# A change to a kernel

A Trainium2 kernel in raw Bass. Each change is traced through the code before it is run; then its result is given, and at the end why.

## The inputs

The reference program's inputs, by name, type and shape:

~~~text
L0_attn_x: float32 [8, 512, 128]
L0_attn_wq: float32 [128, 128]
L0_attn_wk: float32 [128, 128]
L0_attn_wv: float32 [128, 128]
L0_attn_wo: float32 [128, 128]
L0_ffn_Wg: float32 [8, 128]
L0_ffn_W1: float32 [8, 352, 128]
L0_ffn_W2: float32 [8, 128, 352]
L0_ffn_W3: float32 [8, 352, 128]
L1_attn_Wq: float32 [128, 128]
L1_attn_Wk: float32 [128, 128]
L1_attn_Wv: float32 [128, 128]
L1_attn_lambda_params: float32 [4]
L1_attn_g1: float32 [128]
L1_attn_g2: float32 [8]
L1_attn_g3: float32 [128]
L1_attn_W1: float32 [128, 128]
L1_attn_W2: float32 [128, 128]
L1_ffn_router_w: float32 [160, 128]
L1_ffn_expert_bias: float32 [160]
L1_ffn_w_gate: float32 [160, 64, 128]
L1_ffn_w_down: float32 [160, 128, 64]
L1_ffn_w_gate_shared: float32 [64, 128]
L1_ffn_w_down_shared: float32 [128, 64]
~~~

## The kernel

This version passes the check below. Parts that the changes do not touch are left out, as marked.

~~~python
import concourse.bass as bass
from concourse import mybir
from contextlib import ExitStack
import numpy as np
F32 = mybir.dt.float32
BF16 = mybir.dt.bfloat16
I32, U32 = mybir.dt.int32, mybir.dt.uint32
ALU = mybir.AluOpType
ACT = mybir.ActivationFunctionType
AX = mybir.AxisListType
P = 128
D = 128
NB = 8
L = 512
T = L // P
H = 16
HD = D // H
HA = HD + 1
E0, HID0 = 8, 352
U0 = E0 * HID0 // P
E1, INTER = 160, 64
TOPK1 = 8
LAG = 2
RH = 3
TILES = E1 + NB * L * TOPK1 // P
Q = 4
GROUPS = 2 * -(-TILES // (2 * Q * NB))
# ... lines 28 to 33 stand in the diff
LAMBDA_INIT = 0.8 - 0.6 * float(np.exp(-0.3 * 0))
SCALE1 = 1.0 / float(np.sqrt(D // 2))
PER_BATCH = dict(
    xn0_ready=1, xn0T_ps=1, xn0T_ready=1, lg0_ps=1, e0_in=1, e0_ready=1, cw0_ready=1, cw0T_ps=1, cw0T_ready=1,
    rot_ready=1, s_rot_ready=1,
    qkv0_ps=T, rope_ready=T, v0_ready=T, qk0_ready=T, qkT0_ps=T, qkT0_ready=T, qm_ready=T, sc_ps=4 * T, at_ready=4 * T,
    av_ps=T, o0_ready=T, state_read=T - 1, state_ready=T - 1, oT_ps=T, oT_ready=T, sT0_ps=1, sT0_ready=1,
    gT0_ready=1, pT0_ready=1, p0_ps=1, x1_ready=1, xn1_ready=1, xn1T_ps=1, xn1T_ready=1, lg1_ps=1,
    lg1a_ready=1, lg1b_ready=1, probs_ready=1, chosen_ready=1, rank_ps=1, ranka_read=1, rankb_read=1, run_ready=1,
    places_ready=1, idx_ready=1,
    g_ps=U0, up_ps=U0, b_ps=U0, silu_ready=U0, hu_ready=U0, hw_ready=U0, down_done=U0 - 1, acc_done=1,
    xg_ready=1, qkv1_ps=T, mn1_ready=T, mx1_ready=T, ex1_ready=T, v1_ready=T, k1_ready=T, prod1_ready=T, a1_ready=T,
    a1T_ps=T, a1T_ready=1, h1_ps=1, gl_ready=1, o1_ps=1, s1_ready=1, sg_ps=1, sg_ready=1, sh_ps=1, sh_ready=1,
    xt_ps=GROUPS, xt_ready=GROUPS, gt_ps=GROUPS, gt_ready=GROUPS, ht_ps=GROUPS, ht_ready=GROUPS, y_ps=GROUPS, y_ready=GROUPS,
    idxc_ready=1, w8_ready=2 * T, sum_ready=2, g1_ready=2, out_ready=2, gathered_used=2 * T,
    rsq_in=3 + 0, rsq_ready=3 + 0, rsq1_in=2 * T, rsq1_ready=2 * T,
    x_loaded=16, xr_loaded=16, x1_stored=16, xn1T_stored=16, pp_stored=16, scattered=16 * T * TOPK1,
    xin_loaded=16, s1_stored=16, sh_stored=16, rows0_loaded=16 * GROUPS // 2,
    rows1_loaded=16 * GROUPS // 2, y_stored=16 * GROUPS,
    ppf_loaded=16 * 2 * T, x1f_loaded=32, s1f_loaded=32, shf_loaded=32, gath0=16 * TOPK1 * T, gath1=16 * TOPK1 * T,
    out_stored=32,
    dve_link=0, dve_link2=0, dve_link3=0, pool_link=1, pool_link3=2 * T,
)
LINKS = dict(dve_link=105, dve_link2=41, dve_link3=124)
class Seen:
    def __init__(self, sems):
        self.sems, self.count, self.reg, self.first = sems, {n: 0 for n in sems}, None, 0
        self.readers = {}
    def value(self, name, count):
        if self.reg is None:
            return count
        return (self.reg - self.first) * self.sems[name][1] + count
    def next(self, name, by=1):
        self.count[name] += by
# ... lines 68 to 76 left out
    def loop(self, reg, first):
        self.reg, self.first, self.entry = reg, first, dict(self.count)
    def loop_end(self, trips):
        for n, (_, per) in self.sems.items():
            got = self.count[n] - self.entry[n]
            assert got in (0, per), f"{n}: {got} events in the loop's body, {per} declared"
# ... lines 83 to 109 left out
for i, (at, used) in enumerate(((2, 4), (3, 5), (5, 7), (6, 8), (8, 10), (9, 11), (11, 13), (12, None))):
    ENDS.setdefault(at, []).append(("gather", i))
    if used:
        ENDS.setdefault(used, []).append(("weigh", i))
    if i < T:
        ENDS.setdefault(used + 1, []).append(("load_pp", T + i))
ENDS[8].append(("end_sum", 0))
LATE_END = {("weigh", 7), ("load_s1", 1), ("end_sum", 1), ("end_out", 1), ("store_out", 1)}
ENDING = {"load_pp", "load_rest", "load_s1", "gather", "weigh", "end_sum", "end_out", "store_out", "idxc"}
for at, names in ENDS.items():
    STEPS1.setdefault(at, []).extend(names)
def kind(name, t):
    if name in RES:
        return "res"
    if name in ENDING:
        return "late_end" if (name, t) in LATE_END else "end"
    return "late" if (name, t) in LATE else "pre"
def beside(table, u, want):
    for s in table.get(u, []):
        name, t = s if isinstance(s, tuple) else (s, 0)
        if kind(name, t) in want:
            yield name, t
def build(nc, a, out):
    ctx = ExitStack()
    with ctx:
        def sb(name, shape, dt=F32):
            return ctx.enter_context(nc.sbuf_tensor(name, shape, dt))
        def dram(name, shape, dt=F32):
            return nc.dram_tensor(name, shape, dt, kind="Internal").ap()
        w1_0, w3_0 = sb("w1_0", [P, U0 * P]), sb("w3_0", [P, U0 * P])
        w2_0 = sb("w2_0", [P, U0, D])
        wg_1 = sb("wg_1", [P, E1 * INTER])
        wd_1 = sb("wd_1", [P, E1 // 2 * D])
        wgs, wds = sb("wgs", [P, INTER]), sb("wds", [INTER, D])
        wqkv0, wo0, wr0 = sb("wqkv0", [P, 3 * D]), sb("wo0", [P, D]), sb("wr0", [P, E0])
        wqkv1, wf1, wf2, wr1 = sb("wqkv1", [P, 3 * D]), sb("wf1", [P, D]), sb("wf2", [P, D]), sb("wr1", [P, E1])
        bias1, g1c, g2r, g3r, lam = sb("bias1", [P, E1]), sb("g1c", [P, 1]), sb("g2r", [P, HD]), sb("g3r", [P, D]), sb("lam", [P, 4])
        ident, identb = sb("ident", [P, P]), sb("identb", [P, P], BF16)
        before, onesb = sb("before", [P, P], BF16), sb("onesb", [P, P], BF16)
        cosr, sinr = sb("cosr", [P, T, HD]), sb("sinr", [P, T, HD])
# ... lines 150 to 155 stand in the diff
        mx0, l0, e0, sm0 = sb("mx0", [P, T]), sb("l0", [P, T, E0]), sb("e0", [P, T, E0]), sb("sm0", [P, T])
        sc0, m80, sr0 = sb("sc0", [P, T, 14]), sb("m80", [P, T, 8]), sb("sr0", [P, T, 14])
        cwf0, cwr0, cwp0 = sb("cwf0", [P, T, E0]), sb("cwr0", [P, T, E0]), sb("cwp0", [P, T, 3, E0], BF16)
        cw0Tn, cw0T = sb("cw0Tn", [3 * E0, L], BF16), sb("cw0T", [3 * E0, L], BF16)
        rA, rB, rr, qk, vaug = sb("rA", [P, 2 * D]), sb("rB", [P, 2 * D]), sb("rr", [P, 2 * D]), sb("qk", [P, 2 * D]), sb("vaug", [P, H, HA])
        qkT, qm, att = sb("qkT", [P, 2 * P]), sb("qm", [P, 4, P]), sb("att", [P, 4, 4 * P])
        attf = att[:].rearrange("p g c -> p (g c)")
        dn, rc, o0, oT = sb("dn", [P, H]), sb("rc", [P, H]), sb("o0", [P, H, HD]), sb("oT", [P, L])
        state, stmp = sb("state", [P, H * HA]), sb("stmp", [P, H * HA])
        sT0n, sT0, gT, pT = sb("sT0n", [P, L]), sb("sT0", [P, L]), sb("gT", [P, L]), sb("pT", [P, L])
        hs, hw = sb("hs", [P, 2, L]), sb("hw", [P, RH, L])
        xr, x1n, xn1, xn1Tn = sb("xr", [P, T, D]), sb("x1n", [P, T, D]), sb("xn1", [P, T, D]), sb("xn1Tn", [P, L])
        ms1, r1, r1all, s8, s8all = sb("ms1", [P, T]), sb("r1", [P, T]), sb("r1all", [P, NB, T]), sb("s8", [P, T]), sb("s8all", [P, NB, T])
        pp = sb("pp", [P, 2, T, E1])
        place, pr = pp[:, 0, :, :], pp[:, 1, :, :]
        m8, p8 = sb("m8", [P, T, 8]), sb("p8", [P, T, 8])
        idxy = sb("idxy", [P, NB + 1, T * 8], U32)
        idx = sb("idx", [P, T * 8], U32)
        pr2 = attf[:, 0:T * E1].rearrange("p (t e) -> p t e", t=T)
        chosen = attf[:, T * E1:T * E1 * 3 // 2].bitcast(BF16).rearrange("p (t e) -> p t e", t=T)
        run, runn = sb("run", [P, E1]), sb("runn", [P, E1])
        pages, pagesn, new = sb("pages", [P, E1]), sb("pagesn", [P, E1]), sb("new", [P, E1])
        pagesi, ones1 = sb("pagesi", [P, E1], I32), sb("ones1", [P, E1])
        given = sb("given", [P, E1])
        shift, shiftn, dshift = sb("shift", [P, E1]), sb("shiftn", [P, E1]), sb("dshift", [P, E1])
        limit, base, scr = sb("limit", [P, E1]), sb("base", [P, E1]), sb("scr", [P, E1])
        cj, ej, hj, parj = sb("cj", [P, JB]), sb("ej", [P, JB]), sb("hj", [P, JB]), sb("parj", [P, JB])
        hji, tabi = sb("hji", [P, JB], I32), sb("tabi", [P, 2, JB], I32)
        w2f = w2_0[:].rearrange("p u d -> p (u d)")
        half_of = qm[:].rearrange("p a b -> p (a b)")
        tabs = [w2f[0:1, 2048:2560].bitcast(I32), w3_0[0:1, 2048:2560].bitcast(I32)]
        xin, xgT, r1c = sb("xin", [P, L]), xn0, sb("r1c", [P, T])
        xgT = xn0[:].rearrange("p t d -> p (t d)")
        coef, lw = sb("coef", [P, HD]), sb("lw", [P, 4])
        mn1, mxq1, ex1, qk1, v1, qc1 = rA, rB, rr, qk, sb("v1", [P, D]), sb("qc1", [P, D])
        prodA = attf[:, 0:HD * D].rearrange("p (e d h) -> p e d h", e=HD, d=HD)
        prodB = attf[:, HD * D:2 * HD * D].rearrange("p (h d e) -> p h d e", h=H, d=HD)
        kv1, at1, sq1, ss1, rd1, a1 = sb("kv1", [P, HD, HD]), sb("at1", [P, H, HD]), sb("sq1", [P, H, HD]), sb("ss1", [P, H]), sb("rd1", [P, 1]), sb("a1", [P, H, HD])
        a1b, a1T, gl, s1b, sg, shb = xn1, oT, sT0, x1n, pT, xr
        idxc, s8c = sb("idxc", [P, 2, T * 8], U32), sb("s8c", [P, 2, T])
        xg = w1_0[:, 0:2 * Q * D].rearrange("p (r q d) -> p r q d", r=2, q=Q)
        h1d = w1_0[:, 2 * Q * D:3 * Q * D].rearrange("p (q s i) -> p q s i", q=Q, s=2)
        xgTt, hT, ys = xn0T, xn0Tn, hs
        y8 = w2f[:, 0:2048].rearrange("p (r k d) -> p r k d", r=2, k=8)
        terms = hw[:].rearrange("p a b -> p (a b)")[:, 0:TOPK1 * E1].rearrange("p (k e) -> p k e", e=E1)
        w8, g1 = sb("w8", [P, T, 8]), w1_0[:, 2048:2560]
        acc = w1_0[:, 1536:2048].rearrange("p (t d) -> p t d", t=T)
        x1f, s1f, shf, outs = (w3_0[:, i * T * D:(i + 1) * T * D].rearrange("p (t d) -> p t d", t=T) for i in range(4))
        rows = dram("rows", (NJ * P, D))
        y_d = dram("y_rows", (NG * Q * P, D))
        tab_d = dram("tile_table", (2, JB * P), I32)
        x1_d, s1_d, sh_d = dram("x1_d", (NB, P, T, D)), dram("s1_d", (NB, P, T, D)), dram("sh_d", (NB, P, T, D))
        xn1T_d, pp_d = dram("xn1T_d", (NB, P, L)), dram("pp_d", (NB, P, 2, T, E1))
        ps = {n: ctx.enter_context(nc.psum_tensor(n, [P, 512], F32)) for n in ("G0", "G1", "B", "V", "ACC", "U", "X0", "X1")}
        G, B, V = [ps["G0"], ps["G1"]], ps["B"], ps["V"]
# ... lines 211 to 217 stand in the diff
                 (causal, "causal"), (headm, "headm"), (blockd, "blockd"), (wo0, "wo0"), (sel0, "sel0"),
                 (wqkv1, "wqkv1"), (wf1, "wf1"), (wf2, "wf2"), (wr1, "wr1"), (bias1, "bias1"), (g1c, "g1c"),
                 (g2r, "g2r"), (g3r, "g3r"), (lam, "lam"), (before, "before"), (onesb, "onesb"), (jcol, "jcol"), (hid, "hid")]
        x_v = a["x"].rearrange("(b t p) d -> b p t d", b=NB, p=P)
        out_v = out.rearrange("(b t p) d -> b p t d", b=NB, p=P)
        block = ctx.enter_context(nc.Block())
        def layer0(seen, fori, f0):
            f0(-1, False, {"pre"})
            f0(0, True, {"pre"})
            f0(1, True, {"res", "pre"})
            f0(2, True, {"res", "pre"})
            with fori(3, NB - 1) as g:
                seen.loop(g, 3)
                f0(g, True, {"res", "pre"})
                seen.loop_end(NB - 4)
            f0(NB - 1, True, {"res"})
            f0(NB, False, {"res"})
        def layer1_passes(seen, fori, f):
            f(0, {"pre"})
            with fori(1, FIRST_END) as b:
                seen.loop(b, 1)
                f(b, {"pre", "late"})
                seen.loop_end(FIRST_END - 1)
            f(FIRST_END, {"pre", "late", "end"})
            with fori(FIRST_END + 1, NB) as b:
                seen.loop(b, FIRST_END + 1)
                f(b, {"pre", "late", "end", "late_end"})
                seen.loop_end(NB - FIRST_END - 1)
        def ended(b, half):
            return (b - FIRST_END) * 2 + half
        def done(eng, name, n):
            if not (isinstance(n, int) and n < 0):
                eng.wait_ge(sem[name], n + 1)
        def settled(eng, seen, name, by=1):
            if seen.count[name]:
                eng.wait_ge(sem[name], seen.value(name, seen.count[name]))
            seen.next(name, by)
        @block.sync
        def _(sp):
            seen = Seen(sems)
            def load(dst, src, name):
                sp.dma_start(dst, src).then_inc(sem[name], 16)
            load(xs[:], x_v[0], "x_loaded")
            load(xr[:], x_v[0], "xr_loaded")
            for t, n in small:
                sp.dma_start(t[:], a[n]).then_inc(loaded["small"], 16)
# ... lines 264 to 272 stand in the diff
                if "res" in want:
                    sp.wait_ge(*seen.next("x1_ready"))
                    load(x1_d[b - 1], x1n[:], "x1_stored")
                    if not (isinstance(b, int) and b >= NB):
                        load(xr[:], x_v[b], "xr_loaded")
                if "pre" in want:
                    sp.wait_ge(*seen.next("xn0_ready"))
                    if more_x:
                        load(xs[:], x_v[b + 2], "x_loaded")
                if "res" in want:
                    sp.wait_ge(*seen.next("xn1T_ready"))
# ... lines 284 to 289 stand in the diff
            f0(2, True, {"res", "pre"})
            with sp.Fori(3, NB - 2) as g:
                seen.loop(g, 3)
                f0(g, True, {"res", "pre"})
                seen.loop_end(NB - 5)
            f0(NB - 2, True, {"res", "pre"}, more_x=False)
            f0(NB - 1, True, {"res"})
            f0(NB, False, {"res"})
            sp.wait_ge(once["tab_ready"], 1)
            sp.dma_start(tab_d.rearrange("f (k p) -> p f k", p=P), tabi[:], allow_slow_non_contiguous=True).then_inc(once["tab_out"], 16)
            sp.wait_ge(once["tab_out"], 16)
            for f in range(2):
# ... lines 302 to 308 stand in the diff
            rows_v = rows.rearrange("(g q p) d -> g p q d", q=Q, p=P)
            def load_rows(n, par):
                done(sp, "xt_ps", n - 2)
                load(xg[:, par, :, :], rows_v[n], f"rows{par}_loaded")
            y_v = y_d.rearrange("(g q p) d -> g p q d", q=Q, p=P)
            def store_y(n, par):
                done(sp, "y_ready", n)
                sp.dma_start(y_v[n], ys[:, par, :].rearrange("p (q d) -> p q d", q=Q)).then_inc(once[f"yst{par}"], 16)
            LAGY = 5
            def s_load_pp(i, b):
                if seen.count["ppf_loaded"] >= 16 * T:
                    sp.wait_ge(*seen.next("w8_ready"))
                seen.next("ppf_loaded", 16)
                load(pp[:, :, i % T, :], pp_d[ended(b, i // T)][:, :, i % T, :], "ppf_loaded")
            def s_load_rest(half, b):
                load(x1f, x1_d[ended(b, half)], "x1f_loaded")
                load(shf, sh_d[ended(b, half)], "shf_loaded")
            def s_load_s1(half, b):
                sp.wait_ge(sem["s1_stored"], (ended(b, half) + 1) * 16)
                load(s1f, s1_d[ended(b, half)], "s1f_loaded")
            def s_store_out(half, b):
                sp.wait_ge(*seen.next("out_ready"))
                load(out_v[ended(b, half)], outs, "out_stored")
            steps = {n[2:]: f for n, f in locals().items() if n.startswith("s_")}
            def ends(b, u, want):
                for name, i in beside(STEPS1, u, want):
                    if name in steps:
                        steps[name](i, b - 1 if (name, i) in LATE_END else b)
            def layer1(b, want):
                for u in range(GROUPS):
                    n = b * GROUPS + u
                    if u == 0:
                        settled(sp, seen, "xg_ready")
                        settled(sp, seen, "sg_ps")
                        load(xin[:], xn1T_d[b], "xin_loaded")
                    load_rows(n, u % 2)
                    if not (isinstance(b, int) and n < LAGY):
                        store_y(n - LAGY, (u - LAGY) % 2)
                    if u == 6:
                        sp.wait_ge(*seen.next("sh_ready"))
                        load(sh_d[b], shb[:], "sh_stored")
                    if u == 4 and "late" in want:
                        sp.wait_ge(*seen.next("s1_ready"))
                        load(s1_d[b - 1], s1b[:], "s1_stored")
                    ends(b, u, want)
            layer1_passes(seen, sp.Fori, layer1)
            for n in range(NG - LAGY, NG):
                store_y(n, n % 2)
            sp.wait_ge(*seen.next("s1_ready"))
# ... lines 358 to 360 left out
            sp.wait_ge(sem["out_stored"], 16 * NB)
            sp.wait_ge(sem["sh_stored"], 16 * NB)
            for par in range(2):
                sp.wait_ge(once[f"yst{par}"], 16 * NG // 2)
        @block.tensor
        def _(pe):
# ... lines 367 to 460 left out
            def s_router1(t):
# ... lines 462 to 464 left out
                for t in range(T):
                    bank = (X0, V)[t // 2]
                    last = nc.tensor.matmul(bank[:, (t % 2) * E1:(t % 2 + 1) * E1], xn1Tn[:, t * P:(t + 1) * P], wr1[:],
# ... lines 468 to 470 left out
            def s_rank(t):
# ... lines 472 to 474 left out
                for t in range(T):
                    o = (X0, X1)[t // 2][:, (t % 2) * E1:(t % 2 + 1) * E1]
# ... lines 477 to 479 left out
                for t in range(T):
                    last = nc.tensor.matmul(V[:, 0:E1], onesb[:], chosen[:, t, :], start=(t == 0), stop=(t == T - 1))
# ... lines 482 to 520 left out
            def others(table, u, want):
                for name, t in beside(table, u, want):
                    if name in steps:
                        steps[name](t)
            def f0(b, units, want):
                if isinstance(b, int) and b == 0:
                    pe.wait_ge(loaded["f0"], 48)
                if units:
                    pe.wait_ge(*seen.next("rot_ready"))
                for s in range(4 * (U0 + LAG)):
                    u, part = divmod(s, 4)
                    if units and u < U0 and part == 0:
# ... lines 533 to 537 left out
                    if units and u < U0 and part == 1:
# ... lines 539 to 543 left out
                    if units and u < U0 and part == 2:
# ... lines 545 to 549 left out
                    if units and u >= LAG and part == 3:
# ... lines 551 to 556 left out
                    others(STEPS, s, want)
                if units:
                    seen.readers["ACC"] = ["gT0_ready"]
            pe.wait_ge(loaded["small"], 16 * len(small))
            pe.wait_ge(once["const_ready"], 1)
            layer0(seen, pe.Fori, f0)
            pe.wait_ge(once["half_in"], 1)
            for bank in ("X0", "X1", "V"):
                reuse(bank)
            for k in range(JB):
                last = nc.tensor.matmul(X0[:, k * P:(k + 1) * P], parj[:, k:k + 1].broadcast_to([P, P]), ident[:], start=True, stop=True)
            last.then_inc(once["half_ps"], 1)
            pe.wait_ge(once["half_ready"], 1)
            pe.wait_ge(loaded["w1"], 64)
            pe.wait_ge(loaded["tab"], 32)
            pe.wait_ge(once["phase2"], 1)
            def columns(field, n, high):
                _, at = nc.values_load_multi_w_load_instructions(
                    tabs[field][:, bass.ds(n * Q, Q)], engines=[mybir.EngineType.PE], min_val=0, max_val=high,
                    skip_runtime_bounds_check_because="the table's experts are held below E1")
                return at
            def group(n, b, u, stages):
                def has(k):
                    return k in stages and not (isinstance(b, int) and b == 0 and u < k)
                if has(0):
                    pe.wait_ge(sem[f"rows{u % 2}_loaded"], (b * (GROUPS // 2) + u // 2 + 1) * 16)
                    done(pe, "xt_ready", n - 1)
                    for q in range(Q):
                        last = nc.tensor.transpose(G[0][:, q * P:(q + 1) * P], xg[:, u % 2, q, :], ident[:])
                    last.then_inc(sem["xt_ps"], 1)
                if has(1):
                    done(pe, "xt_ready", n - 1)
                    done(pe, "gt_ready", n - 2)
                    at = columns(0, n - 1, (E1 - 1) * INTER)
                    for q in range(Q):
                        last = nc.tensor.matmul(B[:, q * INTER:(q + 1) * INTER], xgTt[:, q * P:(q + 1) * P],
                                                wg_1[:, bass.ds(at[q], INTER)], start=True, stop=True)
                    last.then_inc(sem["gt_ps"], 1)
                if has(2):
                    done(pe, "gt_ready", n - 2)
                    done(pe, "ht_ready", n - 3)
                    for q in range(Q):
                        last = nc.tensor.transpose(V[:, q * P:(q + 1) * P], h1d[:, q, :, :].rearrange("p a i -> p (a i)"), ident[:])
                    last.then_inc(sem["ht_ps"], 1)
                if has(3):
                    done(pe, "ht_ready", n - 3)
                    done(pe, "y_ready", n - 4)
                    at = columns(1, n - 3, (E1 // 2 - 1) * D)
                    for q in range(Q):
                        last = nc.tensor.matmul(ACC[:, q * P:(q + 1) * P], hT[:, q * P:(q + 1) * P],
                                                wd_1[:, bass.ds(at[q], D)], start=True, stop=True)
                    last.then_inc(sem["y_ps"], 1)
            def layer1(b, want):
                for u in range(GROUPS):
                    group(b * GROUPS + u, b, u, {0, 1, 2, 3})
                    others(STEPS1, u, want)
# ... lines 613 to 619 left out
        def _(act):
# ... lines 621 to 631 left out
            def s_cw0T_copy(t):
                copy(cw0Tn[:], X1[:, :].bitcast(BF16)[0:3 * E0, 0:L], "cw0T_ps", "cw0T_ready")
# ... lines 634 to 676 left out
            def others(table, u, want):
                for name, t in beside(table, u, want):
                    if name in steps:
                        steps[name](t)
            def f0(b, units, want):
                for s in range(4 * U0):
                    u, part = divmod(s, 4)
                    if units and part == (1 if s > 4 else 1):
# ... lines 685 to 688 left out
                    others(STEPS, s, want)
                if units:
                    seen.next("hw_ready", 2)
            act.wait_ge(once["coef_in"], 2)
            nc.scalar.activation(lw[:, 2:4], lw[:, 0:2], ACT.Exp).then_inc(once["coef_exp"], 1)
            layer0(seen, act.Fori, f0)
            def group(n, b, u, stages):
                def has(k):
                    return k in stages and not (isinstance(b, int) and b == 0 and u < k)
# ... lines 698 to 701 left out
                if has(1):
                    done(act, "gt_ps", n - 1)
                    done(act, "ht_ps", n - 2)
                    nc.scalar.activation(h1d[:], B[:, 0:Q * INTER].rearrange("p (q i) -> p q i", q=Q).unsqueeze(2)
                                         .broadcast_to([P, Q, 2, INTER]), ACT.Silu).then_inc(sem["gt_ready"], 1)
                if has(3):
                    done(act, "y_ps", n - 3)
                    par = (u - 3) % 2 if u < 10 ** 6 else (n - 3) % 2
                    if not (isinstance(b, int) and b == 0 and u < 5):
                        k = (b * (GROUPS // 2) + (u - 3) // 2) if u < 10 ** 6 else (n - 3) // 2
                        act.wait_ge(once[f"yst{par}"], k * 16)
                    nc.scalar.activation(ys[:, par, :], ACC[:, :], ACT.Copy).then_inc(sem["y_ready"], 1)
            def layer1(b, want):
                for u in range(GROUPS):
                    group(b * GROUPS + u, b, u, {0, 1, 3})
                    others(STEPS1, u, want)
            act.wait_ge(once["phase2"], 1)
            layer1_passes(seen, act.Fori, layer1)
            for k in range(1, 4):
                group(NG - 1 + k, NB, 10 ** 6, {1, 3} if k == 1 else {3})
            for last in ({"late"}, {"late_end"}):
                for u in range(GROUPS):
                    others(STEPS1, u, last)
        @block.gpsimd
        def _(pool):
            seen = Seen(sems)
            def rsqrt(v, name="rsq"):
                pool.wait_ge(*seen.next(name + "_in"))
                nc.gpsimd.tensor_tensor(v, v, neg_half[:, 0:v.shape[1]], ALU.pow).then_inc(sem[name + "_ready"], 1)
            def waited(name):
                if seen.count[name]:
                    pool.wait_ge(sem[name], seen.value(name, seen.count[name]))
                seen.next(name)
                nc.gpsimd.tensor_tensor(ppause[:], neg_half[:, 0:1], neg_half[:, 0:1], ALU.mult).then_inc(sem[name], 1)
            def s_norm0a(t):
                rsqrt(rs[:])
            def s_res_add(t):
                rsqrt(rs[:])
            def s_res_norm(t):
                rsqrt(r1[:])
            def s_scatter(t):
                pool.wait_ge(*seen.next("idx_ready"))
                waited("pool_link")
                for t in range(T):
                    for k in range(TOPK1):
                        pool.indirect_dma_start(rows, bass.IndirectOffsetOnAxis(ap=idx[:, t * 8 + k:t * 8 + k + 1], axis=0), xn1[:, t, :], None)\
                            .then_inc(sem["scattered"], 16)
            step_of = [0]
            def s_gather(i):
# ... lines 751 to 757 stand in the diff
                if c > 0 or seen.reg is not None:
                    pool.wait_ge(sem["gathered_used"], seen.value("gathered_used", c))
                seen.next("gathered_used")
                waited("pool_link3")
                t = i % T
                for k in range(TOPK1):
                    pool.indirect_dma_start(y8[:, i % 2, k, :], None, y_d, bass.IndirectOffsetOnAxis(
                        ap=idxc[:, i // T, t * 8 + k:t * 8 + k + 1], axis=0)).then_inc(sem[f"gath{i % 2}"], 16)
            def s_mix1a(t):
                rsqrt(ss1[:], "rsq1")
            def s_mix1b(t):
                rsqrt(rd1[:], "rsq1")
            steps = {n[2:]: f for n, f in locals().items() if n.startswith("s_")}
            def others(n, table, want, b=0):
                step_of[0] = b
                for u in range(n):
# ... lines 774 to 785 stand in the diff
            layer1_passes(seen, pool.Fori, lambda b, want: others(GROUPS, STEPS1, want, b))
        @block.vector
        def _(dve):
            seen = Seen(sems)
            LK = ["dve_link"]
            def link(ins):
                seen.next(LK[0])
                ins.then_inc(sem[LK[0]], 1)
                return ins
            def join():
                if seen.count[LK[0]]:
                    dve.wait_ge(sem[LK[0]], seen.value(LK[0], seen.count[LK[0]]))
            def join_alone():
                join()
                nc.vector.memset(pause[:], 0.0)
            def ask(ins, name="rsq"):
                ins.then_inc(sem[name + "_in"], 1)
                seen.next(name + "_in")
            def take(name="rsq"):
                dve.wait_ge(*seen.next(name + "_ready"))
            def norm_ask(src):
                for t in range(T):
                    link(nc.vector.bn_stats(st[:, t, :], src[:, t, :]))
                join_alone()
                for t in range(T):
                    link(nc.vector.bn_aggr(mv[:, t, :], st[:, t, :]))
                join()
                ask(nc.vector.tensor_scalar(rs[:], mv[:, :, 1], LN_EPS, None, ALU.add))
            def norm_take(src, dst, name):
                take()
                for t in range(T):
                    last = nc.vector.tensor_scalar(dst[:, t, :], src[:, t, :], mv[:, t, 0:1], rs[:, t:t + 1], ALU.subtract, ALU.mult)
                last.then_inc(sem[name], 1)
            def parts(cw, rest, out_p, name):
                link(nc.vector.tensor_copy(out_p(0), cw))
# ... lines 821 to 831 left out
            def s_exp0(t):
# ... lines 833 to 836 left out
                nc.vector.tensor_tensor(l0[:], lgt, mx0[:].unsqueeze(2).broadcast_to([P, T, E0]), ALU.subtract).then_inc(sem["e0_in"], 1)
            def s_topk0a(t):
# ... lines 839 to 843 left out
                link(nc.vector.tensor_tensor(sc0[:, :, 0:E0], e0[:], sm0[:].unsqueeze(2).broadcast_to([P, T, E0]), ALU.mult))
# ... lines 845 to 847 left out
            def s_topk0b(t):
# ... lines 849 to 859 left out
                link(nc.vector.tensor_tensor(cwf0[:], cwf0[:], sm0[:].unsqueeze(2).broadcast_to([P, T, E0]), ALU.mult))
                join()
                parts(cwf0[:], cwr0[:], lambda i: cwp0[:, :, i, :], "cw0_ready")
            def s_rope(t):
                dve.wait_ge(*seen.next("qkv0_ps"))
                x = X0[:, 0:2 * D].rearrange("p (h m) -> p h m", m=HD)
                c = cosr[:, t, :].unsqueeze(1).broadcast_to([P, 2 * H, HD])
# ... lines 867 to 870 left out
                for j in range(2):
                    link(nc.vector.tensor_tensor(op[:, :, :, j], xp[:, :, :, 1 - j],
                                                 s[:, :, j].unsqueeze(1).broadcast_to([P, 2 * H, HD // 2]), ALU.mult))
                join()
                nc.vector.tensor_tensor(rr[:], rA[:], rB[:], ALU.add).then_inc(sem["rope_ready"], 1)
            def s_qkT_copy(t):
                dve.wait_ge(*seen.next("qkT0_ready"))
                nc.vector.tensor_tensor(qm[:], qkT[:, 0:P].unsqueeze(1).broadcast_to([P, 4, P]),
                                        headm[:].unsqueeze(2).broadcast_to([P, 4, P]), ALU.mult).then_inc(sem["qm_ready"], 1)
            def mask(g):
                dve.wait_ge(*seen.next("sc_ps"))
                nc.vector.tensor_tensor(att[:, g, :].rearrange("p (r i) -> p r i", r=4),
                                        (X0, X1)[g % 2][:, :].rearrange("p (r i) -> p r i", r=4),
                                        causal[:].unsqueeze(1).broadcast_to([P, 4, P]), ALU.mult).then_inc(sem["at_ready"], 1)
# ... lines 885 to 890 left out
            def s_o_norm(t):
# ... lines 892 to 904 left out
                nc.vector.tensor_tensor(o0[:], u[:, :, 0:HD], rc[:].unsqueeze(2).broadcast_to([P, H, HD]), ALU.mult)\
# ... lines 906 to 911 left out
            def s_res_add(t):
# ... lines 913 to 915 left out
                nc.vector.tensor_tensor(x1n[:], xr[:], X0[:, :].rearrange("p (t d) -> p t d", t=T), ALU.add).then_inc(sem["x1_ready"], 1)
                dve.wait_ge(*seen.next("x1_ready"))
                norm_ask(x1n)
            def s_res_norm(t):
                settled(dve, seen, "scattered", 16 * T * TOPK1)
                norm_take(x1n, xn1, "xn1_ready")
# ... lines 922 to 929 left out
            def s_probs1(t):
                dve.wait_ge(*seen.next("lg1_ps"))
                settled(dve, seen, "pp_stored", 16)
                for i, (bank, done_) in enumerate(((X0, "lg1a_ready"), (V, "lg1b_ready"))):
                    nc.vector.tensor_tensor(place[:, 2 * i:2 * i + 2, :], bank[:, 0:2 * E1].rearrange("p (t e) -> p t e", t=2),
                                            bias1[:].unsqueeze(1).broadcast_to([P, 2, E1]), ALU.add).then_inc(sem[done_], 1)
# ... lines 936 to 952 left out
            def s_place_a(t):
                dve.wait_ge(*seen.next("rank_ps"))
                nc.vector.tensor_tensor(runn[:], run[:], V[:, 0:E1], ALU.add).then_inc(sem["run_ready"], 1)
# ... lines 956 to 964 left out
                link(nc.vector.tensor_copy(hj[:, 0:1], given[:, E1 - 1:E1]))
# ... lines 966 to 975 left out
            def s_place_b(t):
                link(nc.vector.scalar_tensor_tensor(shift[:], new[:], 0.0, dshift[:], ALU.is_equal, ALU.mult))
                link(nc.vector.tensor_scalar(scr[:], dshift[:], float(P), None, ALU.mult))
                for i, bank in enumerate((X0, X1)):
                    link(nc.vector.tensor_tensor(pr2[:, 2 * i:2 * i + 2, :], bank[:, 0:2 * E1].rearrange("p (t e) -> p t e", t=2),
                                                 limit[:].unsqueeze(1).broadcast_to([P, 2, E1]), ALU.is_le))
                join()
                link(nc.vector.tensor_tensor(shift[:], shift[:], shiftn[:], ALU.add))
                link(nc.vector.tensor_tensor(pr2, pr2, scr[:].unsqueeze(1).broadcast_to([P, T, E1]), ALU.mult))
                for i, (bank, done_) in enumerate(((X0, "ranka_read"), (X1, "rankb_read"))):
                    nc.vector.tensor_tensor(place[:, 2 * i:2 * i + 2, :], bank[:, 0:2 * E1].rearrange("p (t e) -> p t e", t=2),
                                            base[:].unsqueeze(1).broadcast_to([P, 2, E1]), ALU.add).then_inc(sem[done_], 1)
# ... lines 988 to 996 left out
            def s_place_c(t):
# ... lines 998 to 1008 left out
                link(nc.vector.scalar_tensor_tensor(cj[:], cj[:], E1 - 0.5, cj[:], ALU.is_lt, ALU.mult))
# ... lines 1010 to 1020 left out
            def s_mix1a(t):
# ... lines 1022 to 1025 left out
                link(nc.vector.tensor_tensor(qc1[:].rearrange("p (h e) -> p h e", h=H), qk1[:, 0:D].rearrange("p (h e) -> p h e", h=H),
                                             coef[:].unsqueeze(1).broadcast_to([P, H, HD]), ALU.mult))
                dve.wait_ge(*seen.next("v1_ready"))
                k = qk1[:, D:2 * D].rearrange("p (h e) -> p e h", h=H).unsqueeze(2).broadcast_to([P, HD, HD, H])
                v = v1[:].rearrange("p (h d) -> p d h", h=H).unsqueeze(1).broadcast_to([P, HD, HD, H])
# ... lines 1031 to 1034 left out
                q = qc1[:].rearrange("p (h e) -> p h e", h=H).unsqueeze(2).broadcast_to([P, H, HD, HD])
                kv = kv1[:].rearrange("p e d -> p d e").unsqueeze(1).broadcast_to([P, H, HD, HD])
# ... lines 1037 to 1045 left out
            def s_mix1b(t):
                take("rsq1")
                link(nc.vector.tensor_tensor(sq1[:], at1[:], ss1[:].unsqueeze(2).broadcast_to([P, H, HD]), ALU.mult))
                join()
                link(nc.vector.tensor_tensor(a1[:], sq1[:], g2r[:].unsqueeze(1).broadcast_to([P, H, HD]), ALU.mult))
# ... lines 1051 to 1060 left out
            def s_idxc(t):
                link(nc.vector.tensor_copy(s8c[:], s8all[:, bass.ds(ended(bres[0], 0), 2), :]))
                nc.vector.tensor_copy(idxc[:], idxy[:, bass.ds(ended(bres[0], 0), 2), :]).then_inc(sem["idxc_ready"], 1)
            def s_weigh(i):
# ... lines 1065 to 1067 left out
                link(nc.vector.max(p8[:, t, :], place[:, t, :]))
                join()
                for k in range(TOPK1):
                    link(nc.vector.scalar_tensor_tensor(terms[:, k, :], place[:, t, :], p8[:, t, k:k + 1], pr[:, t, :], ALU.is_equal, ALU.mult,
                                                        accum_out=w8[:, t, k:k + 1]))
                join()
                nc.vector.tensor_scalar(w8[:, t, :], w8[:, t, :], s8c[:, i // T, t:t + 1], None, ALU.mult).then_inc(sem["w8_ready"], 1)
                dve.wait_ge(*seen.next("w8_ready"))
                dve.wait_ge(*seen.next(f"gath{i % 2}", 16 * TOPK1))
                y = y8[:, i % 2, :, :]
                link(nc.vector.tensor_tensor(y, y, w8[:, t, :].unsqueeze(2).broadcast_to([P, 8, D]), ALU.mult))
                join()
                nc.vector.tensor_reduce(acc[:, t, :], y.rearrange("p k d -> p d k"), AX.X, ALU.add).then_inc(sem["gathered_used"], 1)
            def s_end_sum(half):
                settled_all("gathered_used")
                dve.wait_ge(*seen.next("shf_loaded", 16))
                nc.vector.tensor_tensor(acc, acc, shf, ALU.add).then_inc(sem["sum_ready"], 1)
            def s_end_out(half):
                dve.wait_ge(*seen.next("g1_ready"))
                dve.wait_ge(*seen.next("s1f_loaded", 16))
                link(nc.vector.tensor_tensor(s1f, s1f, g1.rearrange("p (t d) -> p t d", t=T), ALU.mult))
                join()
                dve.wait_ge(*seen.next("x1f_loaded", 16))
                settled(dve, seen, "out_stored", 16)
                nc.vector.tensor_tensor(outs, x1f, s1f, ALU.add).then_inc(sem["out_ready"], 1)
            def settled_all(name):
                dve.wait_ge(*seen.next(name, T))
            def s_s1(t):
                dve.wait_ge(*seen.next("o1_ps"))
                settled(dve, seen, "s1_stored", 16)
                nc.vector.tensor_tensor(s1b[:], a1b[:], X0[:, :].rearrange("p (t d) -> p t d", t=T), ALU.add).then_inc(sem["s1_ready"], 1)
            steps = {n[2:]: f for n, f in locals().items() if n.startswith("s_")}
            def others(table, u, want):
                for name, t in beside(table, u, want):
# ... lines 1102 to 1109 stand in the diff
                    dve.wait_ge(*seen.next("cw0T_ready"))
                    settled(dve, seen, "acc_done")
                    link(nc.vector.tensor_copy(cw0T[:], cw0Tn[:]))
                    nc.vector.tensor_copy(xn0T[:], xn0Tn[:]).then_inc(sem["rot_ready"], 1)
                for s in range(4 * U0):
                    u, part = divmod(s, 4)
                    if units and part == 2:
                        dve.wait_ge(*seen.next("silu_ready"))
                        dve.wait_ge(*seen.next("up_ps"))
                        nc.vector.tensor_tensor(hs[:, u % 2, :], hs[:, u % 2, :], U[:, :], ALU.mult).then_inc(sem["hu_ready"], 1)
                        dve.wait_ge(*seen.next("hu_ready"))
                        dve.wait_ge(*seen.next("b_ps"))
                        if u >= RH:
                            dve.wait_ge(*seen.next("down_done"))
                        nc.vector.tensor_tensor(hw[:, u % RH, :], hs[:, u % 2, :], B[:, :], ALU.mult).then_inc(sem["hw_ready"], 1)
                    if units and s == 4:
                        dve.wait_ge(*seen.next("sT0_ready"))
                        if "res" in want:
                            dve.wait_ge(sem["pT0_ready"], seen.value("pT0_ready", seen.count["pT0_ready"] + 1))
                        nc.vector.tensor_copy(sT0[:], sT0n[:]).then_inc(sem["s_rot_ready"], 1)
                    others(STEPS, s, want)
                if "res" in want:
                    seen.next("pT0_ready")
                if units:
                    seen.next("down_done", RH - 1)
            dve.wait_ge(loaded["small"], 16 * len(small))
            nc.vector.memset(sc0[:], -1.0)
            nc.vector.memset(idxy[:], 0)
            for v, x in ((run, 1.0), (ones1, 1.0), (pages, 0.0), (given, 0.0), (shift, 0.0), (ej, 0.0)):
                link(nc.vector.memset(v[:], x))
            nc.vector.memset(vaug[:], 1.0).then_inc(once["const_ready"], 1)
            lm = lam[:].rearrange("p (a b) -> p a b", b=2)
            nc.vector.tensor_tensor(lw[:, 0:2], lm[:, :, 0], lm[:, :, 1], ALU.mult).then_inc(once["coef_in"], 1)
            link(nc.vector.memset(coef[:], SCALE1))
            nc.vector.tensor_scalar(g2r[:], g2r[:], 1.0 - LAMBDA_INIT, None, ALU.mult).then_inc(once["coef_in"], 1)
            dve.wait_ge(once["coef_exp"], 1)
# ... lines 1146 to 1151 left out
            layer0(seen, dve.Fori, f0)
# ... lines 1153 to 1160 left out
            nc.vector.tensor_scalar(tabi[:, 1, :], hj[:], float(D), None, ALU.mult).then_inc(once["tab_ready"], 1)
            nc.vector.scalar_tensor_tensor(parj[:], hj[:], -2.0, ej[:], ALU.mult, ALU.add).then_inc(once["half_in"], 1)
            dve.wait_ge(once["half_ps"], 1)
            nc.vector.tensor_scalar(half_of, X0[:, :], hid[:, 0:1], None, ALU.is_equal).then_inc(once["half_ready"], 1)
            dve.wait_ge(once["half_ready"], 1)
            dve.wait_ge(sem["scattered"], 16 * T * TOPK1 * NB)
# ... lines 1167 to 1169 left out
            nc.vector.memset(pause[:], 0.0).then_inc(once["phase2"], 1)
            LK[0] = "dve_link2"
            def group(n, b, u):
                if isinstance(b, int) and b == 0 and u < 2:
# ... lines 1174 to 1176 left out
                nc.vector.tensor_tensor(hT[:].rearrange("p (q r) -> p q r", q=Q), V[:, :].rearrange("p (q r) -> p q r", q=Q),
                                        half_of[:, bass.ds((n - 2) * Q, Q)].unsqueeze(2).broadcast_to([P, Q, P]), ALU.mult)\
                    .then_inc(sem["ht_ready"], 1)
            def layer1(b, want):
                if isinstance(b, int) and b == FIRST_END:
# ... lines 1182 to 1184 left out
                for u in range(GROUPS):
                    group(b * GROUPS + u, b, u)
                    others(STEPS1, u, want)
# ... lines 1188 to 1193 left out
def kernel(**inputs):
# ... lines 1195 to 1205 left out
    def rows(v):
        return _np.broadcast_to(v.reshape(1, -1), (P, v.size))
    inv_freq = (f4(1.0) / _np.power(f4(10000.0), _np.arange(0, HD, 2, dtype=f4) / f4(HD), dtype=f4)).astype(f4)
    freqs = (_np.arange(L, dtype=f4)[:, None] * inv_freq[None, :]).astype(f4)
    cos, sin = _np.cos(freqs.astype(_np.float64)), _np.sin(freqs.astype(_np.float64))
    cosr = _np.repeat(cos, 2, axis=1)
    sinr = _np.stack([-sin, sin], axis=-1).reshape(L, HD)
    pos = _np.arange(P)
    sel0 = _np.tile((_np.arange(U0 * P)[None, :] // HID0 == _np.arange(E0)[:, None]), (3, 1))
    given = {
        "x": i["L0_attn_x"].reshape(NB * L, D),
# ... lines 1217 to 1226 left out
        "bias1": rows(i["L1_ffn_expert_bias"]),
        "g1c": i["L1_attn_g1"].reshape(P, 1),
        "g2r": rows(i["L1_attn_g2"]),
        "g3r": rows(i["L1_attn_g3"]),
        "lam": rows(i["L1_attn_lambda_params"]),
        "wg_1": i["L1_ffn_w_gate"].reshape(-1, D).T,
        "wd_1": tiles(i["L1_ffn_w_down"].transpose(0, 2, 1).reshape(-1, D), E1 // 2).reshape(P, -1),
# ... lines 1234 to 1254 left out
    out = nc.dram_tensor("out_dram", (NB * L, D), F32, kind="ExternalOutput").ap()
    build(nc, aps, out)
    r = _run(nc, [arrays], core_ids=[0])
    return r.results[0]["out_dram"].reshape(NB, L, D)
~~~

## The check

Each version is built for the chip and then run in the instruction-level simulator with its race detector on. The run must end, and the outputs must be finite and agree with the reference within bounds. A version can fail by a data race, a semaphore race, a deadlock, NaN or inf, wrong values, a read of memory that it has not written, or a refusal by the build. The simulator fills memory that was never written with NaN and refuses most reads of bytes that still belong to an earlier tile.

## Change 1, to the kernel above

~~~diff
--- before.py
+++ after.py
@@ -28,6 +28,9 @@
 NG = GROUPS * NB
 NJ = NG * Q
 JB = -(-NJ // P)
+MORE_PAGES = L * TOPK1 // P
+FIRST_PAGES = E1 + MORE_PAGES
+assert FIRST_PAGES + (NB - 1) * MORE_PAGES <= NJ and NJ % (NB - 1) == 0
 LN_EPS = 1e-5
 ATT_EPS = 1e-6
 RMS_EPS = float(np.finfo(np.float32).eps)
@@ -150,6 +153,7 @@
         causal, headm, blockd = sb("causal", [P, P]), sb("headm", [P, 4]), sb("blockd", [P, H * HA])
         sel0 = sb("sel0", [3 * E0, U0 * P], BF16)
         jcol, hid = sb("jcol", [P, JB]), sb("hid", [P, 1])
+        zero = sb("zero", [P, D])
         neg_half, pause, ppause = sb("neg_half", [P, H]), sb("pause", [P, 1]), sb("ppause", [P, 1])
         xs, xn0, xn0Tn, xn0T = sb("xs", [P, T, D]), sb("xn0", [P, T, D]), sb("xn0Tn", [P, L]), sb("xn0T", [P, L])
         st, mv, rs = sb("st", [P, T, 6]), sb("mv", [P, T, 2]), sb("rs", [P, T])
@@ -211,7 +215,7 @@
         ACC, U, X0, X1 = ps["ACC"], ps["U"], ps["X0"], ps["X1"]
         sems = {n: (ctx.enter_context(nc.semaphore(n)), LINKS.get(n, per)) for n, per in PER_BATCH.items()}
         sem = {n: s for n, (s, _) in sems.items()}
-        loaded = {n: ctx.enter_context(nc.semaphore(f"{n}_loaded")) for n in ("small", "f0", "w1", "zeros", "tab")}
+        loaded = {n: ctx.enter_context(nc.semaphore(f"{n}_loaded")) for n in ("small", "f0", "w1", "zeros", "y_zeros", "tab")}
         once = {n: ctx.enter_context(nc.semaphore(n)) for n in ("const_ready", "zero_ready", "coef_in", "coef_exp", "half_in", "half_ps",
                                                                 "tab_ready", "tab_out", "half_ready", "phase2", "yst0", "yst1", "neg_ready")}
         small = [(wqkv0, "wqkv0"), (wr0, "wr0"), (ident, "ident"), (identb, "identb"), (cosr, "cosr"), (sinr, "sinr"),
@@ -264,9 +268,10 @@
             for t, n in ((w1_0, "w1_0"), (w3_0, "w3_0"), (w2_0, "w2_0")):
                 sp.dma_start(t[:], a[n]).then_inc(loaded["f0"], 16)
             sp.wait_ge(once["zero_ready"], 1)
-            for r_d in (rows, y_d):
-                sp.dma_start(r_d.rearrange("(p j r) d -> p j (r d)", p=P, r=T), x1n[:].rearrange("p t d -> p (t d)").unsqueeze(1).broadcast_to([P, NJ // T, L]))\
-                    .then_inc(loaded["zeros"], 16)
+            def clear(pages_d, first, n, name):
+                sp.dma_start(pages_d.rearrange("(j p) d -> p j d", p=P)[:, bass.ds(first, n), :], zero[:].unsqueeze(1).broadcast_to([P, n, D]))\
+                    .then_inc(loaded[name], 16)
+            clear(rows, 0, FIRST_PAGES, "zeros")
             for t, n in ((wg_1, "wg_1"), (wd_1, "wd_1"), (wgs, "wgs"), (wds, "wds")):
                 sp.dma_start(t[:], a[n]).then_inc(loaded["w1"], 16)
             def f0(b, units, want, more_x=True):
@@ -284,6 +289,9 @@
                     load(xn1T_d[b - 1], xn1Tn[:], "xn1T_stored")
                     sp.wait_ge(*seen.next("places_ready"))
                     load(pp_d[b - 1], pp[:], "pp_stored")
+                if units and "res" in want:
+                    clear(rows, (b - 1) * MORE_PAGES + FIRST_PAGES, MORE_PAGES, "zeros")
+                    clear(y_d, (b - 1) * (NJ // (NB - 1)), NJ // (NB - 1), "y_zeros")
             f0(-1, False, {"pre"})
             f0(0, True, {"pre"})
             f0(1, True, {"res", "pre"})
@@ -302,7 +310,8 @@
                 sp.dma_start(tabs[f], tab_d[f:f + 1, :]).then_inc(loaded["tab"], 16)
             sp.wait_ge(loaded["tab"], 32)
             sp.wait_ge(sem["scattered"], 16 * T * TOPK1 * NB)
-            sp.wait_ge(loaded["zeros"], 32)
+            sp.wait_ge(loaded["zeros"], 16 * NB)
+            sp.wait_ge(loaded["y_zeros"], 16 * (NB - 1))
             sp.wait_ge(sem["x1_stored"], 16 * NB)
             sp.wait_ge(sem["xn1T_stored"], 16 * NB)
             sp.wait_ge(sem["pp_stored"], 16 * NB)
@@ -751,7 +760,7 @@
                 if i == 0:
                     pool.wait_ge(*seen.next("idxc_ready"))
                 if i % T == 0:
-                    groups = (E1 + L * TOPK1 // P) // Q + ended(step_of[0], i // T) * (L * TOPK1 // P // Q)
+                    groups = FIRST_PAGES // Q + ended(step_of[0], i // T) * (MORE_PAGES // Q)
                     for par in range(2):
                         pool.wait_ge(once[f"yst{par}"], groups * 8)
                 c = seen.count["gathered_used"] - 1
@@ -774,12 +783,12 @@
                     for name, t in beside(table, u, want):
                         if name in steps:
                             steps[name](t)
-            nc.gpsimd.memset(x1n[:], 0.0).then_inc(once["zero_ready"], 1)
+            nc.gpsimd.memset(zero[:], 0.0).then_inc(once["zero_ready"], 1)
             nc.gpsimd.memset(neg_half[:], -0.5).then_inc(once["neg_ready"], 1)
             pool.wait_ge(once["neg_ready"], 1)
             def f0(b, units, want):
-                if isinstance(b, int) and b == 1:
-                    pool.wait_ge(loaded["zeros"], 32)
+                if "res" in want:
+                    pool.wait_ge(loaded["zeros"], b * 16)
                 others(4 * U0, STEPS, want)
             layer0(seen, pool.Fori, f0)
             pool.wait_ge(once["phase2"], 1)
@@ -1102,8 +1111,6 @@
                     if name in steps:
                         steps[name](t)
             def f0(b, units, want):
-                if isinstance(b, int) and b == 1:
-                    dve.wait_ge(loaded["zeros"], 32)
                 bres[0] = b - 1
                 if units:
                     dve.wait_ge(*seen.next("xn0T_ready"))
~~~

### Trace

1. The hunks, in order.
 - Constants: `MORE_PAGES`, `FIRST_PAGES` and an assert on `NJ`.
 - SBUF: new `zero`, [P, D] F32.
 - Semaphores: new `y_zeros`.
 - SP preamble: two full clears of `rows` and `y_d` from `x1n` become one clear of the first pages of `rows` from `zero`.
 - SP `f0`: one clear of `rows` and one of `y_d` per batch.
 - SP after layer 0: waits on `zeros` and `y_zeros` get new counts.
 - Pool `s_gather`: `groups` uses the new names.
 - Pool: the memset targets `zero`; the `zeros` wait moves to every `f0` with "res".
 - DVE: its `zeros` wait is removed.

2. Constants. `TILES` = 160 + 8*512*8/128 = 416. `GROUPS` = 2*ceil(416/64) = 14, `NG` = 112, `NJ` = 448, `JB` = 4. `MORE_PAGES` = 32, `FIRST_PAGES` = 192. The assert reads 192 + 7*32 = 416 <= 448 and 448 % 7 = 0, so it holds. It leaves 32 pages between 416 and 448, which step 8 takes up.

3. Does `zero` fit? Bytes per partition:
 - FFN weights: 3*11264 + 2*40960 + 768 = 116480.
 - Other weights, constants and `sel0`, through `ppause`: 131328.
 - Activations through `rs`: 139664; through `att`: 158960; through `hw`: 181232; through `xn1Tn`: 189424.
 - `pp`, indices and routing vectors through `tabi`: 205456.
 - The rest through `w8`: 210868.
 With `zero`'s 512 the sum is 211380. The Trainium skill's SBUF page gives about 208 KiB usable. About 1,400 bytes stay free, and rounding some two dozen tiny tensors to 32 bytes costs well under 1 KiB. It fits.

4. Who writes `zero`, and may a later write change it? `nc.gpsimd.memset(zero[:], 0.0).then_inc(once["zero_ready"], 1)` precedes `sp.wait_ge(once["zero_ready"], 1)`. No printed line writes it again. `x1n` is no longer a DMA source for the clears, so the removed `dve.wait_ge(loaded["zeros"], 32)`, which kept `s_res_add` from overwriting `x1n`, has nothing left to protect. Closed.

5. Is the clear legal? Destination `(j p) d -> p j d` sliced to [128, n, 128], source `zero` broadcast to [128, n, 128]: shapes agree. The source repeats through a zero step, which the DMA page of the Trainium skill allows. The destination names each element once. For n = 192 there are 128*192 = 24576 runs of 512 bytes over 16 engines, 1536 each, far below 65,535. For y, n = 64 gives 512 each. The register offset stands on the DRAM side.

6. Counts. SP `f0` with `units and "res"` runs for b = 1, 2, 3..5 in the loop, 6 and 7. That is 7 clears each. `zeros` reaches 16 + 7*16 = 128 = `16 * NB`; `y_zeros` reaches 112 = `16 * (NB - 1)`. The y clears cover 0..63, then 64..127, up to 384..447: all of `y_d`. Pool waits `b * 16` for b = 1..8, at most 128. Can Pool's `zeros >= 32` at b = 2 be met by part of the b = 2 clear while the b = 1 clear is unfinished? The DMA page warns of exactly this when two DMAs share a semaphore. SP issues clear(b) after `seen.next("xn1T_ready")` and `seen.next("places_ready")` of batch b-1. Those follow `x1_ready` and `norm_take`, whose `take()` needs Pool's `rsqrt` in the same `f0(b)`, and Pool issues that after its `zeros` wait. So clear(b) cannot be issued until Pool has passed `b * 16`, and at that wait only clears 0..b-1 exist. The suspicion closes. There is no cycle either: Pool's wait at b needs only clear(b-1), issued in SP's previous `f0`.

7. Does a scatter collide with a clear? In Pool `f0(b)` the scatter of batch b-1 may run beside SP's clear(b), which writes pages from 192 + (b-1)*32. After b batches at most 160 + 32*b pages can be in use, ending at that same number. For b = 1: scatter below 192, clear 192..223. For b = 7: scatter below 384, clear 384..415. They are disjoint if pages are handed out in ascending order; the placing arithmetic is partly left out, but the gather's `groups` bound relies on the same order. Each scatter's pages were cleared earlier: at b = 8 the last batch uses pages below 416, and `zeros >= 128` covers them. The y clears end before `store_y` through SP's `y_zeros` wait, and gathers wait on `yst`. The rewritten `groups` expression is 48 + 8*ended in both versions, unchanged.

8. Which pages of `rows` are read in layer 1? `rows_v = rows.rearrange("(g q p) d -> g p q d", q=Q, p=P)` has 112 groups. `layer1` runs `n = b * GROUPS + u` with an unconditional `load_rows(n, u % 2)`. For b = 0, n = 0..13, pages 0..55, cleared by the first clear. For b = 3, n = 42..55, pages 168..223, cleared by the first two. For b = 7, n = 98..111, pages 392..447. The last `rows` clear, at b = 7, starts at 6*32 + 192 = 384 and writes 32 pages, ending at 415. Pages 416..447 have no clear.

9. Could a scatter fill them instead? At most 160 + 256 = 416 pages are ever needed, so no ascending allotment reaches page 416. Even a partly used page would need a clear under its unused rows. The old code cleared `NJ // T` blocks of T rows on each of 128 partitions, all 448 pages. Now n = 104, in b = 7 with u = 6, makes `load(xg[:, par, :, :], rows_v[n], ...)` read pages 416..419, which nobody wrote; n = 105..111 do the same for the rest.

10. What follows from that read? The internal DRAM tensor holds NaN there. If no check stops the load, PE transposes `xg` into `G[0]`, the gate matmul reads the copy, ACT applies `Silu` and `hT`, `ACC` and `ys` carry NaN into `y_d` pages 416..447. Real gathers name only pages below 416, so the final output may be spared, yet the load itself and every consumer work on bytes never written. No printed condition skips the unused groups.

11. Weighing. The semaphores, space and overlap of clears with scatters hold. The hole in `rows` is independent of schedule: 32 pages are loaded by groups 104 to 111 with no writer. The forecast is a failure as a read of never-written memory at those loads or their first consumer. A report as NaN on the way is the near alternative, and a pass remains only if the check looks at nothing but the final output.

Verdict before the run: it reads memory that it has not written, or goes out of bounds (chance of passing: 13 in 100).

### Result

The version produced NaN or inf.

~~~text
NonfiniteError: rows has 65536 nan elements, 100%
~~~

## Trying a fix

Steps 8 and 9 found this fault: `rows` pages 416 to 447 have no clear. The message's 65536 elements of `rows`, 100% NaN, equal one load of Q = 4 pages of 128 by 128, as group 104 makes. The repair must clear those 32 pages before `load_rows`.

~~~diff
--- before.py
+++ after.py
@@ -31,5 +31,6 @@
 MORE_PAGES = L * TOPK1 // P
 FIRST_PAGES = E1 + MORE_PAGES
-assert FIRST_PAGES + (NB - 1) * MORE_PAGES <= NJ and NJ % (NB - 1) == 0
+USED_PAGES = FIRST_PAGES + (NB - 1) * MORE_PAGES
+assert USED_PAGES < NJ and NJ % (NB - 1) == 0
 LN_EPS = 1e-5
 ATT_EPS = 1e-6
@@ -273,4 +274,5 @@
                     .then_inc(loaded[name], 16)
             clear(rows, 0, FIRST_PAGES, "zeros")
+            clear(rows, USED_PAGES, NJ - USED_PAGES, "y_zeros")
             for t, n in ((wg_1, "wg_1"), (wd_1, "wd_1"), (wgs, "wgs"), (wds, "wds")):
                 sp.dma_start(t[:], a[n]).then_inc(loaded["w1"], 16)
@@ -312,5 +314,5 @@
             sp.wait_ge(sem["scattered"], 16 * T * TOPK1 * NB)
             sp.wait_ge(loaded["zeros"], 16 * NB)
-            sp.wait_ge(loaded["y_zeros"], 16 * (NB - 1))
+            sp.wait_ge(loaded["y_zeros"], 16 * NB)
             sp.wait_ge(sem["x1_stored"], 16 * NB)
             sp.wait_ge(sem["xn1T_stored"], 16 * NB)
~~~

The new clear writes pages 416 to 447, which no other clear or scatter touches. It counts on `y_zeros`, so the per-batch thresholds of `zeros` on Pool stay exact. `y_zeros` now receives 8 increments of 16, and SP waits for all 128 before any `load_rows`. No SBUF is added. The remaining risk is that the first failure hid a race between a data-dependent scatter and the clear beside it, or a late count error. Chance of passing: 84 in 100.

The patched version passed the check.

The run confirms that a writer for pages 416 to 447 was all the check still lacked; the patched version was not run on a chip. It cures the fault: SP's `y_zeros` wait holds the loads for the added clear. "The repair must clear those 32 pages" is too strict, since skipping the loads of groups 104 to 111 would also avoid the read. The patch gives up a little of the spreading, as the tail is cleared in SP's preamble. That no scatter touches the tail rests on placing arithmetic partly left out.

## Why change 1 failed

The rule, every byte loaded must have been written, comes from the check. Before the change the full clear of `rows`, all `NJ` pages, met it whatever pages the scatters used, and the unconditional `load_rows(n, u % 2)` relied on that.

On a chip (not run) the tail would hold leftover bytes. Their results go to `y_d` pages 416 to 447, while the last gather waits for 48 + 7*8 = 104 groups, pages below 416. So likely only the checker objects, though the index arithmetic is partly left out.

The trace in hindsight. The cause was found; the outcome was ranked one place off. Steps 8 and 9 decided it. Step 11's "a failure as a read of never-written memory" is false as to the report: the run ended in a `NonfiniteError` on `rows`; the trace held NaN as the near alternative. Step 6's "issued in SP's previous `f0`" is false at b = 1, where clear 0 stands in SP's preamble; no cycle follows. The failing run names `rows` itself, so it leaves open whether the final output would have stayed clean. The patched version keeps the spacing of clears and scatters examined in step 7, and it passed. Steps 7, 9 and 10 lean on placing arithmetic partly left out.

To carry over. When one full clear is split into ranges sized by what the writers can use, compare the union of the ranges with what the readers load, padding pages included; here an assert of 416 <= 448 allowed the gap.
